# A change to a kernel

A Trainium2 kernel in raw Bass. Each change is traced through the code before it is run; then its result is given, and at the end why.

## The inputs

From the reference program:

~~~python
kernel_name = 'mk_adj_resnorm_d4_adj_r2_0249e4'
~~~

The reference program's inputs, by name, type and shape:

~~~text
x: float32 [8, 1024, 128]
adj: float32 [1024, 1024]
L0_gnn_weight: float32 [128, 128]
L0_gnn_bias: float32 [128]
L1_gnn_q: float32 [128, 128]
L1_gnn_k: float32 [128, 128]
L1_gnn_v: float32 [128, 128]
L2_gnn_g_w: float32 [257]
L2_gnn_g_b: float32 []
L2_gnn_weight: float32 [128, 128]
L2_gnn_bias: float32 [128]
L3_gnn_weight: float32 [3, 1, 128, 128]
L3_gnn_bias: float32 [1, 1, 128]
~~~

## The kernel

This version passes the check below. Parts that the changes do not touch are left out, as marked.

~~~python
import concourse.bass as bass
from concourse import mybir
from contextlib import ExitStack
import numpy as np
F32 = mybir.dt.float32
F16 = mybir.dt.float16
U32 = mybir.dt.uint32
ALU = mybir.AluOpType
ACT = mybir.ActivationFunctionType
AX = mybir.AxisListType
B, N, D = 8, 1024, 128
P = 128
C = N // P
HALF = 512
# ... lines 15 to 24 left out
ADJ_UP = 256.0
# ... lines 26 to 36 left out
L2_LINKS = 4
# ... lines 38 to 41 left out
class Count:
    def __init__(self, eng, sem, b, per):
        self.eng, self.sem, self.base, self.per, self.n = eng, sem, b * per, per, 0
    def mark(self, ins):
        ins.then_inc(self.sem, 1)
        self.n += 1
    def wait(self):
        self.eng.wait_ge(self.sem, self.base + self.n)
    def link(self, ins):
        self.mark(ins)
        self.wait()
    def end(self):
        assert self.n == self.per, (self.n, self.per)
# ... lines 55 to 57 left out
def adj_resnorm(nc, x, adj, adj_t, w_first, w2, w3, rows, out):
    ctx = ExitStack()
    with ctx:
# ... lines 61 to 69 left out
        d_hi = sb("d_hi", [P, N], F16)
        d_lo = sb("d_lo", [P, N], F16)
# ... lines 72 to 81 left out
        wmax, wpow, winv = (sb(n_, [P, 5]) for n_ in ("wmax", "wpow", "winv"))
# ... lines 83 to 86 left out
        x0 = sb("x0", [P, C, D])
        xmax, xpow, xinv, c_y0 = (sb(n_, [P, 1]) for n_ in ("xmax", "xpow", "xinv", "c_y0"))
        x0s = sb("x0s", [P, 2, C, D], F16)
# ... lines 90 to 124 left out
        r0 = ps("r0", [P, N])
        r1 = ps("r1", [P, N])
        av = ps("av", [P, 3, HALF])
        m7 = ps("m7", [P, HALF])
        r2 = av[:].rearrange("p a n -> p (a n)")[:, 0:N]
        def cd(ap):
            return ap.rearrange("p (c d) -> p c d", c=C)
        z_all = Stage(x3, xq, rs, pq, u, outb, r0)
# ... lines 133 to 139 stand in the diff
                 "r_mm r_hi r_lo p_mm p_cp u_mm u_ok t_mm q_ok q_hi q_lo o_mm fa f_c stored").split()
        names += [f"ln{k_}{end}" for k_ in range(4) for end in ("", "_r", "_v", "_a")]
        S = {n_: sem(n_) for n_ in names}
        adj_in = [sem(f"adj_in{c}") for c in range(C)]
        row_in = [sem(f"row_in{c}") for c in range(C)]
        block = ctx.enter_context(nc.Block())
        def half(h):
            return slice(h * HALF, (h + 1) * HALF)
        def chunk(c):
            return slice(c * P, (c + 1) * P)
        def half_chunks(h):
            return slice(h * C // 2, (h + 1) * C // 2)
        def is_first(i, n):
            return isinstance(i, int) and i == n
        def x0_of(b):
            return outb if b == 1 else x0
        def y2_src(b, h):
            if is_first(b, B - 1):
                return r1[:, half(h)]
            return r0[:, half(1)] if b in (0, B - 2) and h == 1 else m7[:]
        def row_links(b):
# ... lines 161 to 167 stand in the diff
                    sp.dma_start(xas[1][:, 0:4], w_first).then_inc(S["wq_in"], 16)
            sp.dma_start(x0_of(1)[:], x[1]).then_inc(S["x1_in"], 16)
            sp.dma_start(bias[:], rows.partition_broadcast(P)).then_inc(S["bc_in"], 16)
            for c in range(C):
                if c == len(row_bufs):
                    sp.dma_start(w2_sb[:], w2).then_inc(S["w_in"], 16)
                    sp.dma_start(w3_sb, w3).then_inc(S["w_in"], 16)
                if c >= len(row_bufs):
                    sp.wait_ge(S["deg_ok"], c - len(row_bufs) + 1)
                sp.dma_start(row_bufs[c % len(row_bufs)], adj[chunk(c)]).then_inc(row_in[c], 16)
            out_v = out.rearrange("b (c p) d -> b p c d", p=P)
            sp.wait_ge(S["e0"], 1)
            sp.dma_start(x0[:], x[2]).then_inc(S["x_in"], 16)
            for i in range(2, B):
                if i < B - 1:
                    sp.wait_ge(S["e0"], i + 1)
                    sp.dma_start(x0[:], x[i + 1]).then_inc(S["x_in"], 16)
                sp.wait_ge(S["ln3_a"], i - 1)
                sp.dma_start(out_v[i - 2], outb[:]).then_inc(S["stored"], 16)
            sp.wait_ge(S["ln3_a"], B - 1)
            sp.dma_start(out_v[B - 2], outb[:]).then_inc(S["stored"], 16)
            for h, (first, end) in enumerate(END_PARTS):
                sp.wait_ge(S["ln3_v"], h + 1)
                sp.wait_ge(S["ln3_a"], B + h)
                sp.dma_start(out_v[B - 1][:, first:end], z_end.outb[:, first:end]).then_inc(S["stored"], 16)
            sp.wait_ge(S["stored"], 16 * (B + 1))
        @block.gpsimd
        def _(pool):
# ... lines 196 to 206 left out
            def row_root(b):
                pool.wait_ge(S["e0_c"], row_links(b + 1))
                inverse_root(small[:, 4, ROOT], small[:, 4, ARG]).then_inc(S["norm_r"], 1)
# ... lines 210 to 214 left out
            inverse_root(dis[:], deg[:]).then_inc(S["dis_ok"], 1)
# ... lines 216 to 223 left out
            for h in range(2):
                pool.wait_ge(S["ln1"], LN_LINKS[1] * (B - 1) + LN_ARG[1] * (h + 1))
                inverse_root(small[:, 1, ROOT, half_chunks(h)], small[:, 1, ARG, half_chunks(h)]).then_inc(S["ln1_r"], 1)
# ... lines 227 to 230 left out
            for h, part in enumerate(END_PARTS):
                hc = slice(*part)
                pool.wait_ge(S["ln3"], LN_LINKS[3] * (B - 1) + LN_ARG[3] * (h + 1))
                nc.gpsimd.tensor_tensor(small[:, END, ROOT, hc], small[:, END, ARG, hc], minus_half[:, hc],
                                        ALU.pow).then_inc(S["ln3_r"], 1)
        @block.scalar
        def _(act):
            def copy(dst, src, scale=1.0, **more):
                return nc.scalar.activation(dst, src, ACT.Copy, scale=scale, **more)
# ... lines 240 to 245 stand in the diff
                    copy(a_hi[:, c], adjT[:, c], ADJ_UP).then_inc(S["adj_hi"], 1)
                else:
# ... lines 248 to 254 stand in the diff
            def scale_adj(first, last_):
                for c in range(first, last_):
                    act.wait_ge(S["adj_lo"], c + 1 if c < C - 1 else C + 1)
                    copy(adjT[:, c], adjT[:, c], LO_UP * P_UP).then_inc(S["adj_up"], 1)
            def degrees(first, last_):
                for c in range(first, last_):
                    act.wait_ge(row_in[c], 16)
                    copy(junk[:, c * N:(c + 1) * N] if c < C - 1 else last_junk, row_bufs[c % len(row_bufs)], accum_out=deg[:, c:c + 1]).then_inc(S["deg_ok"], 1)
            def bias_rows():
                act.wait_ge(S["bc_in"], 16)
                act.wait_ge(S["sc_ok"], 1)
                for c in range(C):
                    l_ = copy(b3_rows[:, c], b3_bc[:], root_deg[:, c:c + 1])
# ... lines 268 to 275 left out
            def copy_x2(b):
# ... lines 277 to 280 left out
                copy(x2s[:, 0], xas[b % 2][:], X_UP).then_inc(S["x2_hi"], 1)
            def y2_hi(b, h):
                act.wait_ge(S["y2_mm"], 2 * b + h + 1)
                copy(yT[:, 0, half(h)], y2_src(b, h), Y2_DOWN).then_inc(S["y2_hi"], 1)
            def x3t_hi(z, b, h):
                act.wait_ge(S["x3t_mm"], 2 * b + h + 1)
                copy(z.xq[:, 0, half(h)], z.acc[:, half(h)], X_UP).then_inc(S["x3t_hi"], 1)
            def r_hi(z, b, h):
                act.wait_ge(S["r_mm"], 2 * b + h + 1)
                for j in range(h * C // 2, (h + 1) * C // 2):
                    l_ = copy(z.gr[:, 0, chunk(j)], r2[:, chunk(j)], r_scale[:, j:j + 1])
                l_.then_inc(S["r_hi"], 1)
            def p_copy(z, b):
                act.wait_ge(S["p_mm"], b + 1)
                copy(z.pq[:], cd(z.acc[:]), R_DOWN * Q_DOWN).then_inc(S["p_cp"], 1)
            def q_hi(z, b, h):
# ... lines 297 to 299 left out
                for j in range(h * C // 2, (h + 1) * C // 2):
                    l_ = copy(z.xq[:, 0, chunk(j)], z.pq[:, j], q_scale[:, j:j + 1])
                l_.then_inc(S["q_hi"], 1)
            def y0_hi(b, h, src):
                act.wait_ge(S["y0_mm"], 2 * b + h + 1)
                copy(yT[:, 0, half(h)], src, Y0_DOWN).then_inc(S["y0_hi"], 1)
            def x1t_hi(b, src):
                for h in range(2):
                    act.wait_ge(S["x1t_mm"], 2 * b + h + 1)
                    copy(xts[b % 2][:, 0, half(h)], src[:, half(h)], X_UP).then_inc(S["x1t_hi"], 1)
            def g_hi(b, src):
                for h in range(2):
                    act.wait_ge(S["g_mm"], 2 * b + h + 1)
                    copy(gs[b % 2][:, 0, half(h)], src[:, half(h)], W_DOWN).then_inc(S["g_hi"], 1)
            def v_hi(b, src):
                for h in range(2):
                    act.wait_ge(S["v_mm"], 2 * b + h + 1)
                    copy(vhis[b % 2][:, half_chunks(h), 0:D], cd(src[:])[:, half_chunks(h)], W_DOWN).then_inc(S["v_hi"], 1)
            def v_scaled(b):
                act.wait_ge(S["v_hi"], 2 * (b + 1))
                copy(vhss[b % 2][:, :, 0:D], vhis[b % 2][:, :, 0:D], 1.0 / LO_UP).then_inc(S["v_s"], 1)
            def exponent(i, t):
# ... lines 322 to 325 left out
                dst = (r1, r0)[(t + (i == 0)) % 2]
# ... lines 327 to 329 left out
            def p_hi_part(i, t):
# ... lines 331 to 334 left out
                copy(p_hi[:, s], att[:, s], 1.0 / LO_UP).then_inc(S["ph"], 1)
            def row_squares(b, h):
# ... lines 337 to 339 left out
                l_.then_inc(S["norm_sq"], 1)
            def start():
# ... lines 342 to 346 left out
                for h in range(2):
                    act.wait_ge(S["dg_mm"], h + 1)
                    copy(d_hi[:, half(h)], r0[:, half(h)], 1.0 / ADJ_UP).then_inc(S["dg_hi"], 1)
# ... lines 350 to 443 left out
            def last_x2(h):
                act.wait_ge(S["ln1_v"], B + h)
                act.wait_ge(S["ln1_a"], B + h)
                copy(x2s[:, 0, half_chunks(h)], xa[:, half_chunks(h)], X_UP).then_inc(S["x2_hi"], 1)
# ... lines 448 to 458 left out
            for h in range(2):
                x3t_hi(z_all, B - 2, h)
            for h in range(2):
                r_hi(z_all, B - 2, h)
            act.wait_ge(S["q_lo"], 2 * (B - 2))
            p_copy(z_all, B - 2)
# ... lines 465 to 470 left out
            q_hi(z_all, B - 2, 0)
            q_hi(z_all, B - 2, 1)
# ... lines 473 to 483 left out
        def _(dve):
            tt = nc.vector.tensor_tensor
            ts = nc.vector.tensor_scalar
            stt = nc.vector.scalar_tensor_tensor
# ... lines 488 to 495 left out
            def ln_arg(k_, b, cs=slice(0, C), at=None, before=0):
                ch = Count(dve, S[f"ln{k_}"], b, LN_ARG[k_])
# ... lines 498 to 502 left out
                tt(sm[:, 0], me, mo, ALU.subtract)
                ch.mark(stt(sm[:, 2], st[:, :, 0, 2], 0.0 if k_ == 3 else D * EPS, st[:, :, 1, 2], ALU.add, ALU.add))
                stt(sm[:, 4], me, -1.0, mo, ALU.mult, ALU.subtract)
                ch.wait()
                if k_ == 3:
                    stt(sm[:, 1], sm[:, 0], 0.25, sm[:, 0], ALU.mult, ALU.mult)
                    ch.link(stt(sm[:, 3], sm[:, 2], 1.0 / D, eps_deg[:, cs], ALU.mult, ALU.add))
                    ch.mark(tt(sm[:, ARG], sm[:, 3], sm[:, 1], ALU.add))
                else:
                    ch.link(stt(sm[:, 1], sm[:, 0], 0.25, sm[:, 0], ALU.mult, ALU.mult))
                    if k_ == 2:
                        ch.link(stt(sm[:, 3], sm[:, 2], 1.0 / D, sm[:, 1], ALU.mult, ALU.add))
                        ch.mark(tt(sm[:, ARG], sm[:, 3], dis2[:, cs], ALU.mult))
                    else:
                        ch.mark(stt(sm[:, ARG], sm[:, 2], 1.0 / D, sm[:, 1], ALU.mult, ALU.add))
                ch.end()
            def shift(sm):
                return stt(sm[:, SHIFT], sm[:, 4], 0.5, sm[:, ROOT], ALU.mult, ALU.mult)
# ... lines 521 to 530 left out
                    l_ = ts(t[:, j], t[:, j], sm[:, ROOT, j:j + 1], sm[:, SHIFT, j:j + 1], ALU.mult, ALU.add)
                l_.then_inc(S[f"ln{k_}_v"], 1)
            nc.vector.memset(ones[:], 1.0)
            nc.vector.memset(one_sj[:, :, 0:1], 1.0)
# ... lines 535 to 545 stand in the diff
                dve.wait_ge(S["x_sum"], b + 1)
                ts(xpow[:], m7[:, 4:5], MIN_MAX, None, ALU.max).then_inc(S["x_st"], 1)
            def x0_scales(b):
                ch = Count(dve, S["x_st"], b, 5)
                ch.n = 1
                ch.wait()
                ch.link(ts(xpow[:].bitcast(U32), xpow[:].bitcast(U32), POW2_MASK, None, ALU.bitwise_and))
                ch.link(nc.vector.reciprocal(xinv[:], xpow[:]))
# ... lines 554 to 565 stand in the diff
            def weights_max(first, weights):
                for j, w in enumerate(weights, first):
                    nc.vector.tensor_reduce(wmax[:, j:j + 1], w, AX.X, ALU.max,
                                            apply_absolute_value=True).then_inc(S["w_max"], 1)
# ... lines 570 to 573 left out
            def third_layer_weights():
                ch = Count(dve, S["w3_c"], 0, 2)
                dve.wait_ge(S["w_in"], 16 * 2)
                tt(w3c[:, 2], w3_sb[:, 0], w3_sb[:, 1], ALU.add)
                nc.vector.tensor_copy(w3c[:, 0], w3_sb[:, 2])
                ch.link(stt(w3c[:, 1], w3_sb[:, 2], 4.0, w3_sb[:, 1], ALU.mult, ALU.add))
                ch.link(tt(w3c[:, 2], w3c[:, 2], w3_sb[:, 2], ALU.add))
# ... lines 581 to 583 left out
            def weights_scale(part, cs):
                n_ = cs.stop - cs.start
                dve.wait_ge(S["w_sum"], part + 1)
                w_ch.link(ts(wpow[:, cs], m7[:, 3 * P:3 * P + n_], MIN_MAX, None, ALU.max))
                w_ch.link(ts(wpow[:, cs].bitcast(U32), wpow[:, cs].bitcast(U32), POW2_MASK, None, ALU.bitwise_and))
                w_ch.link(nc.vector.reciprocal(winv[:, cs], wpow[:, cs]))
                w_ch.link(ts(winv[:, cs], winv[:, cs], SUM_UP, None, ALU.mult))
            xw = X_UP * SUM_UP
            def first_coefs():
                ts(c_w0, wpow[:, 0:1], 1.0 / (ADJ_UP * Y0_DOWN * SUM_UP), None, ALU.mult)
                ts(c_tanh, wpow[:, 1:2], 1.0 / (X_UP * xw * W_DOWN * float(np.sqrt(float(D))) * TANH_CAP), None, ALU.mult)
                ts(c_v, wpow[:, 2:3], 1.0 / (xw * W_DOWN), None, ALU.mult)
            def second_coefs():
                ts(c_u, wpow[:, 4:5], 1.0 / xw, None, ALU.mult)
                ts(c_o, wpow[:, 4:5], 1.0 / (xw * R_DOWN * Q_DOWN * ADJ_UP), None, ALU.mult)
            def weights_split(*which):
                parts = ((w0_sb, w0s[:, 0], w0s[:, 1]), (m_sb, ms[:, 0], ms[:, 1]),
                         (v_sb, vs[:, 0], vs[:, 1]), (w2_sb[:], w2s[:, 0], w2s[:, 1]),
                         (w3c, w3s[:, :, 0], w3s[:, :, 1]))
                for j in which:
                    w, hi, lo = parts[j]
                    w_ch.link(ts(hi, w, winv[:, j:j + 1], None, ALU.mult))
                    w_ch.mark(stt(lo, w, winv[:, j:j + 1], hi, ALU.mult, ALU.subtract))
            def gate_range():
                ch = Count(dve, S["wj_c"], 0, 6)
                ch.link(nc.vector.tensor_reduce(wjp[:, 0:1], wj_bc[:], AX.X, ALU.add, apply_absolute_value=True))
# ... lines 610 to 618 left out
            def l2_coef():
                w_ch.link(ts(c_l2, wpow[:, 3:4], 1.0 / (X_UP * SUM_UP * ADJ_UP * Y2_DOWN), None, ALU.mult))
                w_ch.mark(ts(c_l2, c_l2, wr_gb[:, 0:1], None, ALU.mult))
            for c in range(C):
                parts = [slice(0, N)] if c < C - 1 else [half(0), half(1)]
                for n_, part in enumerate(parts):
                    dve.wait_ge(S["adj_hi"], c + 1 + n_)
# ... lines 626 to 638 stand in the diff
                stt(r_scale[:], dis[:], -R_DOWN, dis[:], ALU.mult, ALU.mult)
                stt(q_scale[:], dis[:], -1.0, dis[:], ALU.mult, ALU.mult)
                ts(eps_deg[:], deg[:], EPS, None, ALU.mult)
                nc.vector.memset(vhis[1][:, :, D:D + 1], 1.0)
                nc.vector.memset(vhss[1][:, :, D:D + 1], 1.0 / LO_UP)
                tt(root_deg[:], deg[:], dis[:], ALU.mult).then_inc(S["sc_ok"], 1)
            def split_lo(dst, src, scale, hi, name, count):
                dve.wait_ge(S[name + "_hi"], count)
                stt(dst, src, scale, hi, ALU.mult, ALU.subtract).then_inc(S[name + "_lo"], 1)
            def y2_lo(b, h):
                split_lo(yT[:, 1, half(h)], y2_src(b, h), Y2_DOWN, yT[:, 0, half(h)], "y2", 2 * b + h + 1)
            def sums_read(b, src):
                dve.wait_ge(S["xx_mm"], b + 1)
                nc.vector.tensor_copy(xs[:, 0:3], src[:, 0:3]).then_inc(S["xb_c"], 1)
            def sums(b):
                ch = Count(dve, S["xb_c"], b, 2)
                ch.n = 1
                ch.wait()
                ts(xb[:, 0], xs[:, 0:1].to_broadcast([P, P]), 1.0 / X_UP, None, ALU.mult)
                ch.link(tt(xs[:, 3:4], xs[:, 1:2], xs[:, 2:3], ALU.add))
                ch.end()
                ts(xb[:, 1], xs[:, 3:4].to_broadcast([P, P]), wjp[:, 3:4], None, ALU.mult).then_inc(S["xb_ok"], 1)
            def l2_read(ch, b, src):
                dve.wait_ge(S["rr_mm"], b + 1)
                nc.vector.tensor_copy(tmp[:, 0], src[:, 0:P])
                ch.mark(tt(r2b[:], src[:, P:2 * P], b2_bc[:], ALU.add))
            def l2_rank_one(ch, z, b):
                ch.wait()
                for j in range(C):
                    l_ = stt(z.x3[:, j], tmp[:, 0], sig[:, j:j + 1], xas[b % 2][:, j], ALU.mult, ALU.add)
                ch.mark(l_)
            def l2_row(ch, z):
                ch.wait()
                ch.link(tt(z.x3[:], z.x3[:], row(r2b[:]), ALU.add))
            def l2_end(ch, z, b):
                dve.wait_ge(S["p2_mm"], b + 1)
                ch.link(stt(z.x3[:], cd(z.acc[:]), c_l2, z.x3[:], ALU.mult, ALU.add))
                ch.end()
            def x3t_lo(z, b, h):
                split_lo(z.xq[:, 1, half(h)], z.acc[:, half(h)], X_UP, z.xq[:, 0, half(h)], "x3t", 2 * b + h + 1)
            def r_lo(z, b, h):
                dve.wait_ge(S["r_hi"], 2 * b + h + 1)
                for j in range(h * C // 2, (h + 1) * C // 2):
                    l_ = stt(z.gr[:, 1, chunk(j)], r2[:, chunk(j)], r_scale[:, j:j + 1], z.gr[:, 0, chunk(j)],
                             ALU.mult, ALU.subtract)
                l_.then_inc(S["r_lo"], 1)
            def u_part(z, b):
# ... lines 686 to 688 left out
                stt(z.u[:], cd(r2), c_u, b3_rows[:], ALU.mult, ALU.add).then_inc(S["u_ok"], 1)
            def q_part(z, b, h):
                hc = half_chunks(h)
                dve.wait_ge(S["t_mm"], 2 * b + h + 1)
                dve.wait_ge(S["p_cp"], b + 1)
                stt(z.pq[:, hc], cd(z.acc[:])[:, hc], 2.0 * Q_DOWN / ADJ_UP, z.pq[:, hc],
                    ALU.mult, ALU.add).then_inc(S["q_ok"], 1)
            def q_lo(z, b, h):
                dve.wait_ge(S["q_hi"], 2 * b + h + 1)
                for j in range(h * C // 2, (h + 1) * C // 2):
                    l_ = stt(z.xq[:, 1, chunk(j)], z.pq[:, j], q_scale[:, j:j + 1], z.xq[:, 0, chunk(j)],
                             ALU.mult, ALU.subtract)
                l_.then_inc(S["q_lo"], 1)
            def end_sum(b, h):
                hc = half_chunks(h)
                dve.wait_ge(S["o_mm"], 2 * b + h + 1)
                stt(u[:, hc], cd(r0[:])[:, hc], c_o, u[:, hc], ALU.mult, ALU.add).then_inc(S["fa"], 1)
            def row_sums(b):
                ch = Count(dve, S["e1a_c"], b, 2)
# ... lines 708 to 714 left out
            def attention_residual(b, j):
                o = (j % 3) * AVW
                xa = xas[b % 2]
                return stt(xa[:, j], av[:, j // 3, o:o + D], rinv[:, j:j + 1], xa[:, j], ALU.mult, ALU.add)
            def sj_low():
                return tt(one_sj[:, :, 2], sj[:], one_sj[:, :, 1], ALU.subtract)
            def sj_step(ch, b, step, low=True):
                if step == 0:
                    dve.wait_ge(S["ln1_a"], b + 1 + is_first(b, B - 1))
                    dve.wait_ge(S["ln1_v"], b + 1 + is_first(b, B - 1))
                    ch.link(tt(tmp[:], xas[b % 2][:], row(wj_bc[:]), ALU.mult))
                if step == 1:
                    ch.link(nc.vector.tensor_reduce(sj[:], tmp[:], AX.X, ALU.add))
                    nc.vector.tensor_copy(one_sj[:, :, 1], sj[:])
                if step == 2:
                    ch.link(tt(tmp[:], xas[b % 2][:], row(wi_bc[:]), ALU.mult))
                    if low:
                        sj_low()
                if step == 3:
                    ch.link(nc.vector.tensor_reduce(sig[:], tmp[:], AX.X, ALU.add))
                    ch.link(ts(sig[:], sig[:], wr_gb[:, 1:2], None, ALU.add))
                    ch.end()
            def x2_lo(b):
                dve.wait_ge(S["x2_hi"], b + 1)
                stt(x2s[:, 1], xas[b % 2][:], X_UP, x2s[:, 0], ALU.mult, ALU.subtract).then_inc(S["e1b"], 1)
            def mask(i, t):
                t8, s = i * C, t % RING
                dve.wait_ge(S["ex"], t8 + t + 1)
                tt(att[:, s], att[:, s], adjT[:, t, :], ALU.mult).then_inc(S["pm"], 1)
            def p_lo_part(i, t):
                t8, s = i * C, t % RING
                dve.wait_ge(S["ph"], t8 + t + 1)
                stt(p_lo[:, s], p_hi[:, s], -LO_UP, att[:, s], ALU.mult, ALU.add).then_inc(S["pl"], 1)
            def y0_lo(b, h, src):
                split_lo(yT[:, 1, half(h)], src, Y0_DOWN, yT[:, 0, half(h)], "y0", 2 * b + h + 1)
            def x1t_lo(b, src):
                for h in range(2):
                    split_lo(xts[b % 2][:, 1, half(h)], src[:, half(h)], X_UP, xts[b % 2][:, 0, half(h)], "x1t", 2 * b + h + 1)
            def g_lo(b, src):
                for h in range(2):
                    split_lo(gs[b % 2][:, 1, half(h)], src[:, half(h)], W_DOWN, gs[b % 2][:, 0, half(h)], "g", 2 * b + h + 1)
            def v_lo(b, src):
                for h in range(2):
                    hc = half_chunks(h)
                    split_lo(vlos[b % 2][:, hc], cd(src[:])[:, hc], W_DOWN, vhis[b % 2][:, hc, 0:D], "v", 2 * b + h + 1)
            class Rows:
                def __init__(self, b):
                    self.b, self.xa = b, xas[b % 2]
                    self.ch = Count(dve, S["e0_c"], 0, row_links(b + 1) - row_links(b))
# ... lines 764 to 767 left out
                def y_half(self, h, src):
                    hc = half_chunks(h)
                    dve.wait_ge(S["p0_mm"], 2 * self.b + h + 1)
                    l_ = stt(self.xa[:, hc], cd(src)[:, hc], self.scale, row(b0_bc[:], C // 2), ALU.mult, ALU.add)
# ... lines 772 to 779 left out
                def arg(self):
                    ch = self.ch
                    if self.b < 2:
                        ch.link(tt(pair[:], stats[:, 4, :, :, 1], stats[:, 4, :, :, 1], ALU.mult))
                        ch.link(stt(pair[:], pair[:], D / 2.0, stats[:, 4, :, :, 2], ALU.mult, ALU.add))
                        ch.link(tt(small[:, 4, 0], pair[:, :, 0], pair[:, :, 1], ALU.add))
                    else:
                        dve.wait_ge(S["norm_sq"], 2 * (self.b - 1))
                    ch.mark(ts(small[:, 4, ARG], small[:, 4, 0], NORM_FLOOR * NORM_FLOOR, None, ALU.max))
                    ch.end()
                def residual(self):
                    dve.wait_ge(S["norm_r"], self.b + 1)
                    for j in range(C):
# ... lines 793 to 802 stand in the diff
                rows.y_half(0, r1[:])
                x0_scale_read(1)
                x0_scales(1)
                rows.stats_half(0)
                rows.y_half(1, r1[:])
# ... lines 808 to 815 stand in the diff
                weights_split(1, 2)
                later_max()
# ... lines 818 to 826 stand in the diff
                rows = Rows(1)
                rows.begin()
                rows.y_half(0, r2)
# ... lines 830 to 832 left out
                weights_scale(1, slice(3, 5))
                second_coefs()
                l2_coef()
                for t in range(1, C):
                    mask(0, t)
                    if t == C - 1:
                        x1t_lo(1, r0)
# ... lines 840 to 847 left out
                        ln_begin(0, 1, xas[1])
                    if t == 5:
                        ln_shift(0, 1)
# ... lines 851 to 864 stand in the diff
                ln_begin(1, 0, xas[0])
                mask(1, 2)
                x0_scale_read(2)
# ... lines 868 to 876 left out
                sj_ch = Count(dve, S["sj_c"], 0, 5)
                for k_ in range(2):
                    sj_step(sj_ch, 0, k_)
                mask(1, 5)
                p_lo_part(1, 4)
                weights_split(3, 4)
# ... lines 883 to 902 stand in the diff
                if i > 2:
                    dve.wait_ge(S["stored"], 16 * (i - 2))
                stt(outb[:], u[:], 0.0, x3[:], ALU.max, ALU.add).then_inc(S["f_c"], 1)
            def front(i):
                nxt = i < B - 1
                l2_ch = Count(dve, S["l2_c"], i - 1, L2_LINKS)
                sums_read(i - 1, m7)
                if nxt:
                    x0_scale_read(i + 1)
                sums(i - 1)
                mask(i, 0)
                l2_read(l2_ch, i - 1, m7)
                if nxt:
                    x0_scales(i + 1)
                for t in range(1, C):
                    mask(i, t)
                    p_lo_part(i, t - 1)
                    if t == 4:
                        dve.wait_ge(S["f_c"], i - 1)
                        l2_rank_one(l2_ch, z_all, i - 1)
                    if t == 3:
                        relu_residual(i)
                    if t == 5 and nxt:
                        y2_lo(i - 1, 0)
                p_lo_part(i, C - 1)
                if nxt:
                    x0_lo(i + 1)
                return l2_ch
            def back(i, l2_ch):
                last = i >= 2
                xa, xn = xas[i % 2], xas[(i + 1) % 2]
                sj_ch = Count(dve, S["sj_c"], i, 5)
                if last:
                    y2_lo(i - 1, 1)
                    dve.wait_ge(S["f_c"], i - 1)
                    ln_stats(3, i - 2, outb)
                l2_row(l2_ch, z_all)
                l2_end(l2_ch, z_all, i - 1)
# ... lines 941 to 948 left out
                y0_lo(i + 1, 0, r1[:, half(0)])
# ... lines 950 to 957 left out
                for h in range(2):
                    x3t_lo(z_all, i - 1, h)
                dve.wait_ge(S["e1a"], i + 1)
                ln_stats(1, i, xa)
                y0_lo(i + 1, 1, r1[:, half(1)])
                r_lo(z_all, i - 1, 0)
                rows.y_half(1, r1[:])
                ln_arg(1, i)
                r_lo(z_all, i - 1, 1)
                u_part(z_all, i - 1)
# ... lines 968 to 970 left out
                q_part(z_all, i - 1, 0)
                rows.residual()
                q_lo(z_all, i - 1, 0)
                ln_begin(0, i + 1, xn)
                q_part(z_all, i - 1, 1)
# ... lines 976 to 1005 left out
            def last_norm(h):
                dve.wait_ge(S["ln1_r"], B + h)
                shift(small[:, 1, :, half_chunks(h)]).then_inc(S["ln1"], 1)
# ... lines 1009 to 1012 left out
            def last_x2_lo(h):
                hc = half_chunks(h)
                dve.wait_ge(S["x2_hi"], B + h)
                stt(x2s[:, 1, hc], xa[:, hc], X_UP, x2s[:, 0, hc], ALU.mult, ALU.subtract).then_inc(S["e1b"], 1)
# ... lines 1017 to 1024 left out
            l2_ch = Count(dve, S["l2_c"], B - 2, L2_LINKS)
# ... lines 1026 to 1029 left out
            sj_ch = Count(dve, S["sj_c"], B - 1, 5)
# ... lines 1031 to 1034 left out
            sj_low().then_inc(S["sj_l"], 1)
# ... lines 1036 to 1045 left out
            l2_ch = Count(dve, S["l2_c"], B - 1, L2_LINKS)
# ... lines 1047 to 1074 left out
            stt(outb[:], u[:], 0.0, x3[:], ALU.max, ALU.add).then_inc(S["f_c"], 1)
# ... lines 1076 to 1079 left out
            def end_part(h, first, end):
                hc = slice(first, end)
                dve.wait_ge(S["o_mm"], 2 * B - 1 + h)
                stt(z.u[:, hc], cd((r1[:], r2)[h])[:, hc], c_o, z.u[:, hc], ALU.mult, ALU.add).then_inc(S["fa"], 1)
                dve.wait_ge(S["fa"], 2 * B - 1 + h)
                stt(z.outb[:, hc], z.u[:, hc], 0.0, z.x3[:, hc], ALU.max, ALU.add).then_inc(S["f_c"], 1)
# ... lines 1086 to 1103 left out
        def _(pe):
# ... lines 1105 to 1111 left out
            pe.wait_ge(S["x_max"], 1)
            mm(m7[:, 4:5], ones[:], xmax[:], start=True, stop=True).then_inc(S["x_sum"], 1)
            keep_busy(2)
            pe.wait_ge(S["wq_in"], 16)
            pe.wait_ge(S["x_st"], 1)
            mm(m7[:, 2 * P:3 * P], qT, kT, start=True, stop=True).then_inc(S["m_mm"], 1)
# ... lines 1118 to 1146 left out
            def adj_x0(h, first=0, last_=C, dst=r1, at=None, loops=True):
# ... lines 1148 to 1150 left out
                for n_ in range(first, last_):
                    m = order[n_]
                    if m in own and loops:
                        ends = (base, m * P, (m + 1) * P, base + HALF)
                        pieces = [(a, e) for a, e in zip(ends, ends[1:]) if a < e]
                        for x_part, hi, lo in ((0, a_hi, d_hi), (0, a_lo, d_lo), (1, a_hi, d_hi)):
                            for a, e in pieces:
                                src = lo[:, a:e] if a == m * P else hi[:, m, a:e]
                                l_ = mm(dst[:, a:e], x0s[:, x_part, m], src, start=(n_ == 0 and x_part == 0 and hi is a_hi and a == base),
                                        stop=False, skip_group_check=True)
                        continue
                    l_ = split_product(dst[:, half(h if at is None else at)], x0s[:, 0, m], x0s[:, 1, m], a_hi[:, m, half(h)],
                                       a_lo[:, m, half(h)], n_ == 0, n_ == C - 1)
                    if m in own:
                        for part in range(2):
                            mm(dst[:, chunk(m if at is None else m % (C // 2))], x0s[:, part, m], ident_up[:], start=False, stop=False,
# ... lines 1167 to 1169 left out
            def loop_blocks():
                for h in range(2):
                    for m in range(h * C // 2, (h + 1) * C // 2):
                        dst = r0[:, chunk(m)]
# ... lines 1174 to 1177 left out
            def adj_x2_part(b, part, dst=None):
                h, m0 = part // 4, 2 * (part % 4)
                if part == 4 and dst is None:
                    pe.wait_ge(S["y2_lo"], 2 * b + 1)
                dst = m7[:] if dst is None else dst[:, half(h)]
                for m in range(m0, m0 + 2):
                    l_ = split_product(dst, x2s[:, 0, m], x2s[:, 1, m], a_hi[:, m, half(h)], a_lo[:, m, half(h)],
# ... lines 1185 to 1187 left out
            def sum_x2(dst):
                for j in range(C):
                    mm(dst[:, 0:3], x2s[:, 0, j], one_sj[:, j], start=(j == 0), stop=False, skip_group_check=True)
                    l_ = mm(dst[:, 0:2], x2s[:, 1, j], one_sj[:, j, 0:2], start=False, stop=(j == C - 1),
                            skip_group_check=True)
                l_.then_inc(S["xx_mm"], 1)
            def sums_w2(dst, b):
                pe.wait_ge(S["xb_ok"], b + 1)
                mm(dst[:, 0:P], xb[:, 0], w2_sb[:], start=True, stop=True)
                mm(dst[:, P:2 * P], xb[:, 1], w2_sb[:], start=True, stop=True).then_inc(S["rr_mm"], 1)
# ... lines 1198 to 1207 stand in the diff
                    l_ = split_product(r1[:, half(h)], x0s[:, 0, c], x0s[:, 1, c], a_hi[:, c, half(h)], a_lo[:, c, half(h)],
                                       c == 0, c == C - 1)
                    if c // (C // 2) == h:
                        for part in range(2):
                            l_ = mm(r1[:, chunk(c)], x0s[:, part, c], ident_up[:], start=False, stop=False, skip_group_check=True)
# ... lines 1213 to 1217 left out
            def row_max_sum(b):
                pe.wait_ge(S["x_max"], b + 1)
                mm(m7[:, 4:5], ones[:], xmax[:], start=True, stop=True).then_inc(S["x_sum"], 1)
# ... lines 1221 to 1225 left out
            def g_product(b, dst):
                xt = xts[b % 2]
                for h in range(2):
                    pe.wait_ge(S["x1t_lo"], 2 * b + h + 1)
                    split_product(dst[:, half(h)], ms[:, 0], ms[:, 1], xt[:, 0, half(h)], xt[:, 1, half(h)],
# ... lines 1231 to 1234 left out
            def scores(i, t):
                xt, g = xts[i % 2], gs[i % 2]
                dst = (r1, r0)[(t + (i == 0)) % 2]
                for h in range(2):
                    l_ = split_product(dst[:, half(h)], xt[:, 0, chunk(t)], xt[:, 1, chunk(t)],
                                       g[:, 0, half(h)], g[:, 1, half(h)], True, True)
# ... lines 1241 to 1244 left out
            def attend(i, t):
                vhi, vlo, vhs = vhis[i % 2], vlos[i % 2], vhss[i % 2]
                pe.wait_ge(S["pl"], i * C + t + 1)
                s = t % RING
                for j in range(C):
                    o = (j % 3) * AVW
                    acc = av[:, j // 3, o:o + D + 1]
                    mm(acc, p_hi[:, s, chunk(j)], vhi[:, t, 0:D + 1], start=(t == 0 and j % 3 == 0), stop=False,
                       skip_group_check=True)
                    mm(acc[:, 0:D], p_hi[:, s, chunk(j)], vlo[:, t, :], start=False, stop=False, skip_group_check=True)
                    l_ = mm(acc, p_lo[:, s, chunk(j)], vhs[:, t, 0:D + 1], start=False, stop=(t == C - 1),
                            skip_group_check=True)
                l_.then_inc(S["av_mm"], 1)
            def start():
                pe.wait_ge(S["w_red"], 6)
                layer0_half(0, 0, r1)
                row_max_sum(1)
# ... lines 1262 to 1268 stand in the diff
                adj_x0(1, 4, 6, av[:, 2], 0, False)
                pe.wait_ge(S["w_red"], 10)
                g_product(0, r2)
# ... lines 1272 to 1277 stand in the diff
                weights_sum(1, 3, 5)
                pe.wait_ge(S["v_lo"], 2)
                scores(0, 1)
                next_scores(0, 2)
# ... lines 1282 to 1284 left out
                attend(0, 0)
                for t in range(4, C):
                    next_scores(0, t)
                    attend(0, t - 3)
                pe.wait_ge(S["th"], C - 1)
                x1_t(1, r0)
# ... lines 1291 to 1300 stand in the diff
                next_scores(1, 2)
                next_scores(1, 3)
                row_max_sum(2)
                pe.wait_ge(S["e1a"], 1)
                attend(1, 0)
                next_scores(1, 4)
                attend(1, 1)
                next_scores(1, 5)
                attend(1, 2)
                next_scores(1, 6)
                pe.wait_ge(S["x_st"], 11)
                pe.wait_ge(S["e1b"], 1)
                adj_x2_part(0, 0)
                attend(1, 3)
                next_scores(1, 7)
                adj_x2_part(0, 1)
                attend(1, 4)
                adj_x2_part(0, 2)
# ... lines 1319 to 1332 stand in the diff
                def adj_x2(part):
                    if part == 0:
                        pe.wait_ge(S["l2_c"], L2_LINKS * (i - 1) + 1)
                    adj_x2_part(i - 1, part)
                pe.wait_ge(S["v_lo"], 2 * (i + 1))
# ... lines 1338 to 1340 left out
                if nxt:
                    pe.wait_ge(S["y2_lo"], 2 * (i - 1))
                    row_max_sum(i + 1)
                pe.wait_ge(S["e1b"], i)
                pe.wait_ge(S["y2_lo"], 2 * (i - 1))
                sum_x2(m7)
                next_scores(i, 2)
                if nxt:
                    pe.wait_ge(S["x_st"], 5 * (i + 1) + 1)
                sums_w2(m7, i - 1)
# ... lines 1351 to 1354 left out
                attend(i, 0)
                next_scores(i, 4)
                attend(i, 1)
                adj_x2(2)
                next_scores(i, 5)
                attend(i, 2)
# ... lines 1361 to 1363 left out
                attend(i, 3)
                next_scores(i, 7)
                attend(i, 4)
                if nxt:
                    adj_x2(4)
                    attend(i, 5)
                    for part in range(5, 8):
                        adj_x2(part)
                    attend(i, 6)
                    attend(i, 7)
                else:
                    attend(i, 5)
                    attend(i, 6)
                    attend(i, 7)
                    adj_x2(3)
                    pe.wait_ge(S["th"], (i + 1) * C)
                    for part in range(4, 8):
                        adj_x2_part(i - 1, part, r0)
# ... lines 1382 to 1393 stand in the diff
                pe.wait_ge(S["ln2_v"], i)
                transpose_half(r0, x3, 0).then_inc(S["x3t_mm"], 1)
                pe.wait_ge(S["ln2_a"], i)
                transpose_half(r0, x3, 1).then_inc(S["x3t_mm"], 1)
# ... lines 1398 to 1402 left out
                project(r0, xq, w3s[:, 1, 0], w3s[:, 1, 1]).then_inc(S["p_mm"], 1)
# ... lines 1404 to 1407 left out
                laplacian_part(r0, rs, 0, 0, C // 2)
                pe.wait_ge(S["r_lo"], 2 * i)
                project_half(r2, xq, w3s[:, 2, 0], w3s[:, 2, 1], 1).then_inc(S["u_mm"], 1)
                laplacian_part(r0, rs, 0, C // 2, C).then_inc(S["t_mm"], 1)
                apply_laplacian(r0, rs, C // 2, C).then_inc(S["t_mm"], 1)
                pe.wait_ge(S["q_lo"], 2 * i - 1)
                laplacian_part(r0, xq, 0, 0, C // 2)
                pe.wait_ge(S["q_ok"], 2 * i)
                laplacian_part(r0, xq, 1, 0, C // 2)
                x1_t(i + 1, r1)
                pe.wait_ge(S["q_lo"], 2 * i)
                laplacian_part(r0, xq, 0, C // 2, C).then_inc(S["o_mm"], 1)
# ... lines 1420 to 1422 left out
                laplacian_part(r0, xq, 1, C // 2, C).then_inc(S["o_mm"], 1)
# ... lines 1424 to 1450 left out
            pe.wait_ge(S["y2_lo"], 2 * (B - 1))
            pe.wait_ge(S["th"], C * B)
            project(r0, yT, w2s[:, 0], w2s[:, 1]).then_inc(S["p2_mm"], 1)
            for first in (0, 2):
# ... lines 1455 to 1461 stand in the diff
            project(r1, yT, w2s[:, 0], w2s[:, 1]).then_inc(S["p2_mm"], 1)
            sums_w2(av[:, 2], B - 1)
            pe.wait_ge(S["e1a"], B + 1)
            r_product(z_all, B - 2)
            p_product(z_all)
            u_product(z_all, B - 2)
            pe.wait_ge(S["p_cp"], B - 1)
            apply_laplacian(r0, rs, 0, C // 2).then_inc(S["t_mm"], 1)
            apply_laplacian(r0, rs, C // 2, C - 1)
            x3_t(z_end, B - 1)
            last_chunk(r0, rs, 0, C // 2)
# ... lines 1473 to 1475 left out
            last_chunk(r0, rs, C // 2, C).then_inc(S["t_mm"], 1)
# ... lines 1477 to 1481 left out
            for h in range(2):
                apply_laplacian(r0, xq, h * C // 2, (h + 1) * C // 2).then_inc(S["o_mm"], 1)
# ... lines 1484 to 1515 left out
~~~

## The check

Each version is built for the chip and then run in the instruction-level simulator with its race detector on. The run must end, and the outputs must be finite and agree with the reference within bounds. A version can fail by a data race, a semaphore race, a deadlock, NaN or inf, wrong values, a read of memory that it has not written, or a refusal by the build. The simulator fills memory that was never written with NaN and refuses most reads of bytes that still belong to an earlier tile.

## Change 1, to the kernel above

~~~diff
--- before.py
+++ after.py
@@ -133,7 +133,7 @@
         z_end = Stage(cd(att[:, 0]), x1T, p_hi[:, 0:2], cd(att[:, 1]), cd(att[:, 2]), cd(att[:, 3]), r1)
         names = ("w_in bc_in wq_in iu_ok x_in x1_in ident_ok const_ok m_cp w3_c m_mm w_max w_sum w_red w_ok wj_c "
                  "dg_mm dg_hi dg_lo adj_hi adj_lo adj_up deg_ok sc_ok b3_ok "
-                 "norm_sq norm_r dis_ok x_max x_sum x_st x_hi x_lo "
+                 "norm_sq norm_r dis_ok x_a x_b x_h x_max x_sum x_st x_hi x_lo "
                  "y0_mm y0_hi y0_lo p0_mm e0_c e0 x1t_mm x1t_hi x1t_lo g_mm g_hi g_lo v_mm v_hi v_s v_lo "
                  "s_mm th ex pm ph pl av_mm e1a e1a_c x2_hi sj_c e1b "
                  "sj_l xx_mm xb_c xb_ok y2_mm y2_hi y2_lo rr_mm p2_mm l2_c x3t_mm x3t_hi x3t_lo "
@@ -161,7 +161,8 @@
             return 8 * min(b, 2) + 4 * max(b - 2, 0)
         @block.sync
         def _(sp):
-            sp.dma_start(x0[:], x[0]).then_inc(S["x_in"], 16)
+            for h in range(2):
+                sp.dma_start(x0[:, half_chunks(h)], x[0][:, half_chunks(h)]).then_inc(S[("x_a", "x_b")[h]], 16)
             for c in range(C):
                 sp.dma_start(adjT[:, c, :], adj_t[chunk(c)]).then_inc(adj_in[c], 16)
                 if c == 0:
@@ -240,6 +241,9 @@
             def x0_hi(b):
                 act.wait_ge(S["x_st"], 5 * (b + 1))
                 copy(x0s[:, 0], x0_of(b)[:], xinv[:]).then_inc(S["x_hi"], 1)
+            def first_x0_hi(h):
+                act.wait_ge(S["x_st"], 5)
+                copy(x0s[:, 0, half_chunks(h)], x0[:, half_chunks(h)], xinv[:]).then_inc(S["x_hi"], 1)
             for c in range(C):
                 act.wait_ge(adj_in[c], 16)
                 if c < C - 1:
@@ -248,7 +252,8 @@
                     for h in range(2):
                         copy(a_hi[:, c, half(h)], adjT[:, c, half(h)], ADJ_UP).then_inc(S["adj_hi"], 1)
                 if c == 0:
-                    x0_hi(0)
+                    first_x0_hi(0)
+                    first_x0_hi(1)
                 if c == 1:
                     act.wait_ge(S["m_mm"], 1)
                     copy(m_sb, m7[:, 2 * P:3 * P]).then_inc(S["m_cp"], 1)
@@ -535,11 +540,18 @@
             nc.vector.memset(x1T[:, 0, half(0)], 1.0)
             nc.vector.memset(vhis[0][:, :, D:D + 1], 1.0)
             nc.vector.memset(vhss[0][:, :, D:D + 1], 1.0 / LO_UP).then_inc(S["const_ok"], 1)
+            def first_x0_max():
+                for h in range(2):
+                    dve.wait_ge(S[("x_a", "x_b")[h]], 16)
+                    nc.vector.tensor_reduce(wmax[:, h:h + 1], x0[:, half_chunks(h)].rearrange("p c d -> p (c d)"), AX.X, ALU.max,
+                                            apply_absolute_value=True).then_inc(S["x_h"], 1)
+                dve.wait_ge(S["x_h"], 2)
+                tt(xmax[:], wmax[:, 0:1], wmax[:, 1:2], ALU.max).then_inc(S["x_max"], 1)
             def x0_max(b):
                 if b == 1:
                     dve.wait_ge(S["x1_in"], 16)
                 else:
-                    dve.wait_ge(S["x_in"], 16 * max(b, 1))
+                    dve.wait_ge(S["x_in"], 16 * (b - 1))
                 nc.vector.tensor_reduce(xmax[:], x0_of(b)[:].rearrange("p c d -> p (c d)"), AX.X, ALU.max,
                                         apply_absolute_value=True).then_inc(S["x_max"], 1)
             def x0_scale_read(b):
@@ -554,12 +566,16 @@
                 ch.mark(ts(c_y0[:], xpow[:], 1.0 / SUM_UP, None, ALU.mult))
                 ch.mark(ts(xinv[:], xinv[:], SUM_UP, None, ALU.mult))
                 ch.end()
+            def first_x0_lo(h):
+                hc = half_chunks(h)
+                dve.wait_ge(S["x_hi"], h + 1)
+                stt(x0s[:, 1, hc], x0[:, hc], xinv[:], x0s[:, 0, hc], ALU.mult, ALU.subtract).then_inc(S["x_lo"], 1)
             def x0_lo(b):
-                dve.wait_ge(S["x_hi"], b + 1)
+                dve.wait_ge(S["x_hi"], b + 2)
                 stt(x0s[:, 1], x0_of(b)[:], xinv[:], x0s[:, 0], ALU.mult, ALU.subtract).then_inc(S["x_lo"], 1)
             dve.wait_ge(S["ident_ok"], 3)
             ts(ident_up[:], ident[:], ADJ_UP, None, ALU.mult).then_inc(S["iu_ok"], 1)
-            x0_max(0)
+            first_x0_max()
             x0_scale_read(0)
             x0_scales(0)
             w_ch = Count(dve, S["w_red"], 0, 20)
@@ -626,13 +642,10 @@
                     stt(a_lo[:, c, part], adjT[:, c, part], ADJ_UP, a_hi[:, c, part], ALU.mult,
                         ALU.subtract).then_inc(S["adj_lo"], 1)
                 if c == 0:
-                    x0_lo(0)
+                    first_x0_lo(0)
+                    first_x0_lo(1)
                 if c == 2:
                     first_max()
-                if c == 4:
-                    weights_scale(0, slice(0, 3))
-                    first_coefs()
-                    weights_split(0)
             def row_scales():
                 dve.wait_ge(S["dis_ok"], 1)
                 tt(dis2[:], dis[:], dis[:], ALU.mult)
@@ -793,10 +806,15 @@
                         l_ = stt(self.xa[:, j], self.xa[:, j], small[:, 4, ROOT, j:j + 1], x0_of(self.b)[:, j], ALU.mult, ALU.add)
                     l_.then_inc(S["e0"], 1)
                     dve.wait_ge(S["e0"], self.b + 1)
+            def loop_lo(h):
+                split_lo(d_lo[:, half(h)], r0[:, half(h)], 1.0 / ADJ_UP, d_hi[:, half(h)], "dg", h + 1)
             def start():
+                weights_scale(0, slice(0, 3))
+                first_coefs()
+                x0_max(1)
+                weights_split(0)
                 rows = Rows(0)
                 rows.begin()
-                x0_max(1)
                 y0_lo(0, 0, r1[:, half(0)])
                 y0_lo(0, 1, r1[:, half(1)])
                 dve.wait_ge(S["bc_in"], 16)
@@ -808,8 +826,6 @@
                 rows.stats_half(1)
                 rows.arg()
                 x0_lo(1)
-                for h in range(2):
-                    split_lo(d_lo[:, half(h)], r0[:, half(h)], 1.0 / ADJ_UP, d_hi[:, half(h)], "dg", h + 1)
                 third_layer_weights()
                 rows.residual()
                 ln_begin(0, 0, xas[0])
@@ -818,9 +834,11 @@
                 ln_shift(0, 0)
                 ln_norm(0, 0, xas[0])
                 y0_lo(1, 0, m7[:])
+                loop_lo(0)
                 x1t_lo(0, r1)
                 wj_ch = gate_range()
                 g_lo(0, r2)
+                loop_lo(1)
                 y0_lo(1, 1, av[:, 2])
                 v_lo(0, r1)
                 gate_weights(wj_ch)
@@ -851,14 +869,14 @@
                         ln_norm(0, 1, xas[1])
                 g_lo(1, r1)
                 p_lo_part(0, C - 1)
+                v_lo(1, r0)
                 row_scales()
-                v_lo(1, r0)
+                x0_max(2)
                 row_sums(0)
                 for j in range(C):
                     l_ = attention_residual(0, j)
                 l_.then_inc(S["e1a"], 1)
                 mask(1, 0)
-                x0_max(2)
                 mask(1, 1)
                 p_lo_part(1, 0)
                 dve.wait_ge(S["e1a"], 1)
@@ -883,20 +901,20 @@
                 w_ch.end()
                 mask(1, 6)
                 p_lo_part(1, 5)
-                sj_low()
+                sj_low().then_inc(S["sj_l"], 1)
                 mask(1, 7)
                 p_lo_part(1, 6)
+                l2_ch = Count(dve, S["l2_c"], 0, L2_LINKS)
+                sums_read(0, r0)
+                sums(0)
                 p_lo_part(1, 7)
                 y2_lo(0, 0)
                 sj_step(sj_ch, 0, 2, False)
-                l2_ch = Count(dve, S["l2_c"], 0, L2_LINKS)
-                sums_read(0, m7)
-                sums(0)
+                sj_step(sj_ch, 0, 3)
                 x0_lo(2)
-                sj_step(sj_ch, 0, 3)
-                l2_read(l2_ch, 0, m7)
+                l2_read(l2_ch, 0, r0)
+                l2_rank_one(l2_ch, z_all, 0)
                 y2_lo(0, 1)
-                l2_rank_one(l2_ch, z_all, 0)
                 return l2_ch
             def relu_residual(i):
                 dve.wait_ge(S["fa"], 2 * (i - 1))
@@ -1198,10 +1216,11 @@
             def weights_sum(part, first, end):
                 pe.wait_ge(S["w_max"], end)
                 mm(m7[:, 3 * P:3 * P + end - first], ones[:], wmax[:, first:end], start=True, stop=True).then_inc(S["w_sum"], 1)
-            pe.wait_ge(S["x_lo"], 1)
             for c in range(C):
                 if c == 3:
                     weights_sum(0, 0, 3)
+                if c in (0, C // 2):
+                    pe.wait_ge(S["x_lo"], 1 + 2 * c // C)
                 for h in range(2):
                     if h == 0 or c == C - 1:
                         pe.wait_ge(S["adj_lo"], c + h + 1)
@@ -1262,7 +1281,7 @@
                 layer0_half(0, 1, r1)
                 loop_blocks()
                 keep_busy(10)
-                pe.wait_ge(S["x_lo"], 2)
+                pe.wait_ge(S["x_lo"], 3)
                 adj_x0(0, 0, C, m7, 0, False)
                 adj_x0(1, 0, 4, av[:, 2], 0, False)
                 x1_t(0, r1)
@@ -1272,6 +1291,7 @@
                 adj_x0(1, 6, C, av[:, 2], 0, False)
                 v_product(0, r1)
                 pe.wait_ge(S["g_lo"], 2)
+                pe.wait_ge(S["dg_lo"], 2)
                 scores(0, 0)
                 layer0_half(1, 0, r2)
                 layer0_half(1, 1, r2)
@@ -1291,10 +1311,10 @@
                 attend(0, 5)
                 pe.wait_ge(S["th"], C)
                 g_product(1, r1)
-                attend(0, 6)
                 v_product(1, r0)
                 pe.wait_ge(S["g_lo"], 4)
                 scores(1, 0)
+                attend(0, 6)
                 attend(0, 7)
                 pe.wait_ge(S["v_lo"], 4)
                 scores(1, 1)
@@ -1319,14 +1339,14 @@
                 attend(1, 5)
                 adj_x2_part(0, 3)
                 pe.wait_ge(S["th"], 2 * C)
+                pe.wait_ge(S["sj_l"], 1)
+                sum_x2(r0)
                 adj_x2_part(0, 4, r0)
                 adj_x2_part(0, 5, r0)
                 attend(1, 6)
+                sums_w2(r0, 0)
                 adj_x2_part(0, 6, r0)
-                pe.wait_ge(S["y2_lo"], 1)
-                sum_x2(m7)
                 attend(1, 7)
-                sums_w2(m7, 0)
                 adj_x2_part(0, 7, r0)
             def front(i):
                 nxt = i < B - 1
@@ -1382,12 +1402,12 @@
             def back(i):
                 ahead = 2 * is_first(i, 1)
                 if ahead:
-                    pe.wait_ge(S["x_lo"], i + 2)
+                    pe.wait_ge(S["x_lo"], i + 3)
                     adj_x0(0, 0, ahead)
                 pe.wait_ge(S["y2_lo"], 2 * i)
                 pe.wait_ge(S["th"], (i + 1) * C)
                 project(r0, yT, w2s[:, 0], w2s[:, 1]).then_inc(S["p2_mm"], 1)
-                pe.wait_ge(S["x_lo"], i + 2)
+                pe.wait_ge(S["x_lo"], i + 3)
                 adj_x0(0, ahead)
                 adj_x0(1, 0, C - 3)
                 layer0_half(i + 1, 0, r1)
@@ -1455,7 +1475,7 @@
                 pe.wait_ge(S["e1b"], B + first // 2)
                 for part in (first, first + 1, first + 4, first + 5):
                     adj_x2_part(B - 1, part, r1)
-            pe.wait_ge(S["sj_l"], 1)
+            pe.wait_ge(S["sj_l"], 2)
             sum_x2(av[:, 2])
             x3_t(z_all, B - 2)
             pe.wait_ge(S["y2_lo"], 2 * B)
~~~

### Trace

1. Hunks in order.
- Names: `x_a x_b x_h` added.
- SP: x[0] loads in two halves on `x_a`/`x_b`; `x_in` no longer counts x[0].
- ACT: `first_x0_hi(h)`, so `x_hi` gets two increments for batch 0.
- DVE: `first_x0_max` (wmax columns 0:2 as scratch), `x0_max` wait `16 * (b - 1)`, `first_x0_lo`, `x0_lo` wait `b + 2`; `weights_scale(0)`, `first_coefs` and `weights_split(0)` move into `start`, with `x0_max(1)`.
- DVE: `loop_lo` (d_lo, r0) moves later; `v_lo(1, r0)` goes ahead of `row_scales`; `x0_max(2)` moves up; the tail of batch 1 is reordered and its sums read r0.
- PE: `x_lo` counts shift; `dg_lo` wait added; `attend(0, 6)` goes after `scores(1, 0)`; `sum_x2`/`sums_w2` move from m7 to r0; the `sj_l` target becomes 2.

2. x[0] load. `x[0]` already fills `x0[:]` of [P, C, D], so slicing dimension 1 matches. `half_chunks` gives 0:4 and 4:8. DVE waits 16 on each dedicated semaphore; only the full 16 means the data landed, as the Trainium skill says on DMA, and this gets it. ACT reads x0 after `x_st` >= 5, downstream of both. `x_in` now starts with x[2]: b=2 waits 16, b=3 waits 32, b=7 waits 96; six loads make 96. Consistent.

3. `first_x0_max`. Two reduces write wmax columns 0 and 1, `x_h` reaches 2, DVE waits 2, and `tt` writes xmax with `x_max` 1. Can `first_max` at c == 2 overwrite columns still being read? `x0_scale_read(0)` waits `x_sum` 1, which follows PE's wait on `x_max` 1, so that read is complete. No overlap is left.

4. `x_hi`/`x_lo` counts. Batch 0 gives 2, batch 1 gives 3, batch b gives b+2. `x0_lo(1)` waits 3 and `x0_lo(2)` waits 4. PE: c=0 waits 1 + 0 = 1; c=4 waits 1 + 8 // 8 = 2; start waits 3 for batch 1; `back(i)` waits i+3 for batch i+1. At c=0..3 PE reads chunks 0:4 of both parts: `first_x0_lo(0)` waited `x_hi` 1, so both were written. DVE does a_lo for c=0, then both lows, then c=1; ACT does a_hi 0 and then both highs. No cycle.

5. Moved weight scaling. `weights_scale(0, ...)` reads m7[:, 384:387] after `w_sum` 1. Could PE write the m7 bank meanwhile? After c=3 the printed loop writes r1; `start` first waits `w_red` 6. The count is 4 links + 1 link + 1 mark = 6, all after the m7 read. Only then comes `row_max_sum(1)`. Where `keep_busy` writes is left out. `first_coefs` is unlinked, but the link inside `weights_split(0)` follows it before `rows.begin`. `x0_max(1)` overwrites xmax after `x_sum` 1 was awaited.
Does DVE need anything from PE past that wait before reaching 6? No: `w_sum` 1 is raised at c == 3, before that wait, and `x1_in` by SP; no cycle.

6. `loop_lo`. r0 must hold the loop blocks longer. The PE writes after them are m7, av, r1, r2 (an av view) and r1; the first printed write to r0 is `scores(0, 0)`, dst index (0 + 1) % 2 = 1. It now stands behind `pe.wait_ge(S["dg_lo"], 2)`. Does that wait close a loop? `loop_lo(1)` follows `g_lo(0, r2)`, which needs the earlier g product, and PE already waits `g_lo` 2 just before. d_lo is next read in `back(1)`, past the same wait. Safe.

7. `v_lo(1, r0)` before `row_scales`. `row_scales` memsets column D of vhis[1] and vhss[1], which `attend(1, t)` reads through `0:D + 1`. Formerly `v_lo` 4 implied those memsets; now it does not. Is column D read unwritten? `attend(1, 0)` follows `pe.wait_ge(S["e1a"], 1)`, and that increment is in `attention_residual(0, j)`, after `row_scales` on DVE; the `row_sums(0)` Count separates them. The e1a wait restores the order.
A second question: `bias_rows` on ACT waits `sc_ok`, which `row_scales` raises, while `v_lo(1)` needs ACT's `v_hi` 4. If `bias_rows` preceded `v_hi(1)`, both would hang. The ACT call order is left out, so this cannot be closed or charged.

8. `x0_max(2)` earlier. It waits `x_in` 16. SP issues x[2] after all row DMAs and `e0` 1. `row_scales` just before waited `dis_ok`, which depends on all degrees and so on all row loads. xmax was last read before `x_sum` 2, already awaited. Fine.

9. PE reorder at batch 1. `v_product(1, r0)` follows `g_product(1, r1)`, which waits `x1t_lo` 4, so r0 is free. `scores(1, 0)` goes to r1 after `g_lo` 4. DVE order is `g_lo(1)`, `p_lo_part(0, 7)`, `v_lo(1)`, and nothing printed there needs `attend(0, 6)`. `row_sums(0)` comes later on DVE than the `p_lo` which `attend(0, 7)` needs. `scores(1, 1)` to r0 keeps its `v_lo` 4 wait. The ring waits are left out; with at least four slots (att[:, 3] exists), tile (1, 0) does not need a slot held by tile 6.

10. Sums in r0. PE: `th` 16 frees r0 (scores(1, 7) used index 1, r0); `sj_l` 1 covers one_sj columns 1 and 2, and `e1b` 1 covered x2s. `sum_x2(r0)` writes r0[:, 0:3], in the first half; parts 4 to 7 write `half(1)`, the other 2 KiB bank. DVE `sums_read(0, r0)` therefore runs beside PE writes in a different bank. `sums_w2` waits `xb_ok` 1, after the xs copy, then writes 0:256; `l2_read` waits `rr_mm` 1.
Next writer of that half: `project(r0, ...)` in `back(1)`, after `y2_lo` 2; `y2_lo(0, 1)` now follows both `l2_read` and `l2_rank_one`. `adj_x0(0, 0, 2)` before it targets r1. The first_mm clears in `sums_w2` touch only their own bank, per the Trainium skill's zero-region rule, so half(1)'s accumulation survives.

11. Cycle test of that tail. DVE: `p_lo(1, 6)`, `sums_read` (xx_mm 1), `sums`, `p_lo(1, 7)`. PE: `sum_x2`, parts 4 and 5, `attend(1, 6)` (pl 15, already given), `sums_w2`, part 6, `attend(1, 7)` (pl 16). It proceeds. `sj_low` and `mask(1, 7)` precede and do not need `sum_x2`.
tmp: step 2 writes, step 3 reduces under links, then `l2_read` overwrites tmp[:, 0]. sig is finished by step 3 before `l2_rank_one`. m7 now holds only y2 half 0, and front(2) waits `y2_lo` 2 before reusing it.

12. `sj_l`. The printed increments are batch 0 and the last batch; the final wait is 2. Batch 0 is long past, so only the last `sj_low` can bring 2.

13. Weighing. No printed line shows a fault. The riskiest new access is column D of vhis[1]/vhss[1] after the `v_lo` swap, closed by `pe.wait_ge(S["e1a"], 1)`; next is r0's reuse, closed by the `y2_lo` and `dg_lo` waits. The unprinted ACT order around `bias_rows` remains the main doubt. The forecast is a pass.

Verdict before the run: it passes the check (chance of passing: 82 in 100).

### Result

The version passed the check. It also gave the right result on a Trainium2 chip.

## Why change 1 passed

A near version failed with a semaphore race:

~~~text
SemaphoreRace: DVE (I-1494) waits for semaphore $104 x_in >= 16, which can be met by SP (I-52) (incremented it to 16) and also by SP (I-53) (incremented it to 32): on hardware the wait may pass after either.
~~~

From that version to this one:

~~~diff
--- before.py
+++ after.py
@@ -134,5 +134,5 @@
         names = ("w_in bc_in wq_in iu_ok x_in x1_in ident_ok const_ok m_cp w3_c m_mm w_max w_sum w_red w_ok wj_c "
                  "dg_mm dg_hi dg_lo adj_hi adj_lo adj_up deg_ok sc_ok b3_ok "
-                 "norm_sq norm_r dis_ok x_h x_max x_sum x_st x_hi x_lo "
+                 "norm_sq norm_r dis_ok x_a x_b x_h x_max x_sum x_st x_hi x_lo "
                  "y0_mm y0_hi y0_lo p0_mm e0_c e0 x1t_mm x1t_hi x1t_lo g_mm g_hi g_lo v_mm v_hi v_s v_lo "
                  "s_mm th ex pm ph pl av_mm e1a e1a_c x2_hi sj_c e1b "
@@ -163,5 +163,5 @@
         def _(sp):
             for h in range(2):
-                sp.dma_start(x0[:, half_chunks(h)], x[0][:, half_chunks(h)]).then_inc(S["x_in"], 16)
+                sp.dma_start(x0[:, half_chunks(h)], x[0][:, half_chunks(h)]).then_inc(S[("x_a", "x_b")[h]], 16)
             for c in range(C):
                 sp.dma_start(adjT[:, c, :], adj_t[chunk(c)]).then_inc(adj_in[c], 16)
@@ -543,5 +543,5 @@
             def first_x0_max():
                 for h in range(2):
-                    dve.wait_ge(S["x_in"], 16 * (h + 1))
+                    dve.wait_ge(S[("x_a", "x_b")[h]], 16)
                     nc.vector.tensor_reduce(wmax[:, h:h + 1], x0[:, half_chunks(h)].rearrange("p c d -> p (c d)"), AX.X, ALU.max,
                                             apply_absolute_value=True).then_inc(S["x_h"], 1)
@@ -552,5 +552,5 @@
                     dve.wait_ge(S["x1_in"], 16)
                 else:
-                    dve.wait_ge(S["x_in"], 16 * (b + 1))
+                    dve.wait_ge(S["x_in"], 16 * (b - 1))
                 nc.vector.tensor_reduce(xmax[:], x0_of(b)[:].rearrange("p c d -> p (c d)"), AX.X, ALU.max,
                                         apply_absolute_value=True).then_inc(S["x_max"], 1)
~~~

The change splits the load of `x[0]` into two DMAs that are both in flight before anything waits. The easiest place to break is how DVE learns that each half has landed. Here each half has its own semaphore: SP does `.then_inc(S[("x_a", "x_b")[h]], 16)` and `first_x0_max` does `dve.wait_ge(S[("x_a", "x_b")[h]], 16)`. Each wait has one DMA that can meet it.

The near version put both halves on `x_in` and waited `16 * (h + 1)`. Its message names that: DVE's wait `x_in >= 16` "can be met by SP (I-52) (incremented it to 16) and also by SP (I-53) (incremented it to 32)". These are the two half loads, which are the first two increments of `x_in` and are issued back to back. The Trainium skill's DMA page gives the rule: the engines of a DMA finish independently, and with two DMAs in flight on one semaphore a threshold can pass before the first DMA has fully landed, so each in-flight slot needs its own semaphore. The reduce could then read bytes of x0 not yet loaded.

Moving `x[0]` off `x_in` also resets the later count: `16 * (b - 1)` gives 16 for batch 2 and 96 for batch 7, matching six loads. Each load from `x[3]` on is issued behind a wait on `e0`, whose batch had to read the previous load first, so successive loads on `x_in` do not overlap.

The trace in hindsight. Step 2 decided it: "DVE waits 16 on each dedicated semaphore". It asked for the full 16 and recounted `x_in`: 16, 32, 96, six loads. It did not spell out that a shared semaphore would race, which the near version shows.

Step 7 left open the ACT order of `bias_rows` against `v_hi(1)`, and steps 5 and 9 rested on left-out lines for `keep_busy` and the ring waits; the passing run settles that no deadlock or race was found there, and the chip run gave the right result. The closings of steps 6, 7, 10 and 12 (`dg_lo` before `scores(0, 0)`, `e1a` before `attend(1, 0)`, the r0 bank split, `sj_l` 2) agree with the printed lines.

To carry over. When one DMA load is split into several issued without a wait between them, check that each piece has its own semaphore, or that the consumer waits only for the full total, and recount every later wait on the old semaphore.
